# A change to a kernel

A Trainium2 kernel in raw Bass. Each change is traced through the code before it is run; then its result is given, and at the end why.

## The inputs

From the reference program:

~~~python
kernel_name = 'mk_adj_resnorm_d1_adj_r2_fb9445'
_drawn_inputs = setup_inputs
def setup_inputs(seed: int=0):
    np.random.seed(seed)
    _w = jnp.asarray
    def _rec_inputs():
        import jax
        import jax.numpy as jnp
        _gk = jax.random.key(seed)
        x = -9.806e-05 + 1 * jax.random.normal(jax.random.fold_in(_gk, 1), (4096, 64), jnp.float32)
        _w = (1.0 + jnp.arange(4096, dtype=jnp.float32)) ** (-0.5)
        _w = _w / _w.mean()
        _pij = jnp.clip(0.000488281 * _w[:, None] * _w[None, :], 0.0, 1.0)
        _a = jax.random.uniform(jax.random.fold_in(_gk, 2), (4096, 4096)) < _pij
        adj = _a.astype(jnp.int32)
        return (x, adj)
    x, adj = _rec_inputs()
    def _L0_gnn_setup():
        import jax, jax.numpy as jnp
        import numpy as np
        ALPHA = 0.2
        NEG_BIG = -9000000000000000.0
        key = jax.random.key(seed)
        k1, k2, k3, k4, k5 = jax.random.split(key, 5)
        N, M, F_in, F_out = (4096, 4096, 64, 64)
        item_embs = jax.random.normal(k1, (N, F_in), dtype=jnp.float32)
        entity_embs = jax.random.normal(k2, (M, F_in), dtype=jnp.float32)
        adj = jax.random.randint(k3, (N, M), 0, 2, dtype=jnp.int32)
        W = jax.random.normal(k4, (F_in, F_out), dtype=jnp.float32)
        a = jax.random.normal(k5, (2 * F_out, 1), dtype=jnp.float32)
        return {'item_embs': item_embs, 'entity_embs': entity_embs, 'adj': adj, 'W': W, 'a': a}
    _L0_gnn_all = _L0_gnn_setup()
    _L0_gnn_in = {k: v for k, v in _L0_gnn_all.items() if k in ('entity_embs', 'W', 'a')}
    del _L0_gnn_all
    return {'x': x, 'adj': adj, 'L0_gnn_entity_embs': _L0_gnn_in['entity_embs'], 'L0_gnn_W': _L0_gnn_in['W'], 'L0_gnn_a': _L0_gnn_in['a']}
def setup_inputs(seed=0):
    import zlib
    import numpy as np
    out = dict(_drawn_inputs(seed))
    spreads = {}
    factors = {}
    for name, (base, spread) in spreads.items():
        noise = np.random.default_rng([zlib.crc32(name.encode()), seed]).standard_normal(out[name].shape)
        drawn = base * np.exp(spread * noise) if base else spread * noise
        out[name] = jnp.asarray(drawn.astype(out[name].dtype))
    for name, factor in factors.items():
        out[name] = (out[name] * factor).astype(out[name].dtype)
    return out
~~~

## The kernel

This version passes the check below. Parts that the changes do not touch are left out, as marked.

~~~python
import numpy as np
import concourse.bass as bass
from concourse import mybir
from contextlib import ExitStack
P = 128
N, M, F = 4096, 4096, 64
SIZES = (4, 8, 8, 8, 4)
T = max(SIZES)
NG = len(SIZES)
TILE0 = [sum(SIZES[:g]) for g in range(NG)]
NT = N // P
NB = M // P
STEPS = NG * NB
PAIRS = STEPS // 2
GROUP_PAIRS = NB // 2
CHUNK = 4
CHUNKS = STEPS // CHUNK
LATE = NB // CHUNK - 1
RAWS = 5
RING = 44
SLOTS = 5
XS = 4
LAG = 3
CODES = 32
SPAN = 128.0
FLOOR = 100.0
LIFT = 40.0
LN2 = 0.6931471805599453
Q = 32
QUADS = P // Q
ALPHA = 0.2
CLEAR = 120.0
EPS = 1e-5
HIST_LAG = 3
HIST_END = 22
ACC_AT = 2
TURN_SUMS_AT = 5
TURN_BACK_AT = 10
ELU_AT = 14
SQUARE_AT = 21
HIST_COPY_AT = 23
SPREAD_AT = 24
DECODE_AT = 27
ROW_AT = 27
DROW_AT = 28
FEATURES_AT = 11
NONE_AT = (27, 29)
RESCALE_AT = 30
NONE = 40
FINISH_AT = {7: 0, 13: 1, 17: 2, 18: 3, 19: 4, 20: 5, 24: 6, 25: 7}
ROWS = N // 512
CODES_AT = 7
def attention_layernorm(nc, x, adj, ent_blocks, turned_in, weights_in, out):
    fp32, bf16, i32 = mybir.dt.float32, mybir.dt.bfloat16, mybir.dt.int32
    ALU, ACT, AX = mybir.AluOpType, mybir.ActivationFunctionType, mybir.AxisListType
    def rows(a, g):
        part = a[P * TILE0[g]:P * (TILE0[g] + SIZES[g]), :]
        return part.rearrange("(p t) m -> p t m", p=P)
    ctx = ExitStack()
    with ctx:
        def sb(name, shape, dt):
            return ctx.enter_context(nc.sbuf_tensor(name, shape, dt))
        def ps(name, shape, dt):
            return ctx.enter_context(nc.psum_tensor(name, shape, dt))
        def sem(name):
            return ctx.enter_context(nc.semaphore(name))
        raw = sb("raw", [P, RAWS, T, P * CHUNK], bf16)
        mask = sb("mask", [P, RING, P * T], bf16)
        pb = sb("pb", [P, N], fp32)
        ent_sb = sb("ent_sb", [P, NB, F], fp32)
        x_sb = sb("x_sb", [P, NT, F], fp32)
        wts = sb("wts", [P, SLOTS, P * T], fp32)
        xm = sb("xm", [P, XS, P * T], bf16)
        drow = sb("drow", [P, 2, P * T], bf16)
        codes = sb("codes", [P, NB, CODES], bf16)
        ident = sb("ident", [P, P], bf16)
# ... lines 77 to 87 left out
        qcol = sb("qcol", [P, NB], fp32)
        qneg = sb("qneg", [P, NB], fp32)
        place = sb("place", [P, NB], fp32)
        q_bend = sb("q_bend", [P, NB], fp32)
        q_bias = sb("q_bias", [P, NB], fp32)
# ... lines 93 to 99 left out
        shift = sb("shift", [P, 1], fp32)
# ... lines 101 to 104 left out
        qmin_neg = sb("qmin_neg", [P, 1], fp32)
        qinv = sb("qinv", [P, 1], fp32)
        qstep = sb("qstep", [P, 1], fp32)
        qbase = sb("qbase", [P, 1], fp32)
        key_slope = sb("key_slope", [P, 2], fp32)
        key_base = sb("key_base", [P, 1], fp32)
        base_diff = sb("base_diff", [P, 1], fp32)
        p_base = sb("p_base", [P, NT], fp32)
        empty = sb("empty", [P, NT], fp32)
        st = sb("st", [P, 4, T], fp32)
        dcol = sb("dcol", [P, T], bf16)
        ent_part = sb("ent_part", [P, F], fp32)
        minus_one = sb("minus_one", [P, 1], fp32)
# ... lines 118 to 126 left out
        offs = wts[:, 2, 0:NB * CODES].rearrange("p (b k) -> p b k", k=CODES)
        a_rep = wts[0:F, 4, 0:2 * P].rearrange("f (k m) -> f k m", k=2)
        hist_sb = acc_sb
        x_wa1 = mask[:, RING - 8:RING - 4, :].rearrange("p s n -> p (s n)").bitcast(fp32).rearrange("p (t f) -> p t f", f=F)
        pairs = [ps(f"pairs{i}", [P, 2, P * T], bf16) for i in range(2)]
        acc = [ps(f"acc{i}", [P, 512], fp32) for i in range(2)]
        hist = ps("hist", [P, 512], fp32)
        misc = ps("misc", [P, 512], fp32)
        row_ps = misc[:, :].bitcast(bf16)
        w_in = sem("w_in")
        ent_in = sem("ent_in")
# ... lines 138 to 160 left out
        p_rows = sem("p_rows")
# ... lines 162 to 165 left out
        shift_step = sem("shift_step")
        bias_done = sem("bias_done")
        part_done = sem("part_done")
        none_done = sem("none_done")
        none_mm = sem("none_mm")
        pair_mm = sem("pair_mm")
        act_mask_done = sem("act_mask_done")
        dve_mask_done = sem("dve_mask_done")
        hist_mm = sem("hist_mm")
        hist_copied = sem("hist_copied")
        spread_mm = sem("spread_mm")
        st_step = sem("st_step")
# ... lines 178 to 180 left out
        x_done = sem("x_done")
        z_done = sem("z_done")
        w_done = sem("w_done")
# ... lines 184 to 199 left out
        block = ctx.enter_context(nc.Block())
        def cols(g):
            return P * SIZES[g]
        def half(g):
            return SIZES[g] // 2
        def fourth(g):
            return -(-SIZES[g] // QUADS)
        def fourths(g):
            return [(k, t, min(fourth(g), SIZES[g] - t)) for k, t in enumerate(range(0, SIZES[g], fourth(g)))]
        def features_at(g, t):
            at = P * (t % half(g)) + F * (t // half(g))
            return slice(at, at + F)
        def none_half(g):
            return e[:, :, :].rearrange("p t f -> p (t f)")[:, 0:P * half(g)]
        def made_by(s):
            if s < 0:
                return GROUP_PAIRS
            first = NB - (RING - NB)
            return min(PAIRS, (s + RING) // 2 if s >= first else GROUP_PAIRS + GROUP_PAIRS * s // first)
        def by_dve(j):
            g, k = divmod(j, GROUP_PAIRS)
            return g == 0 and k in (13, 15) or g == 1 and k % 2 == 1 or g == 2 and k in (1, 4, 8, 12)
        def by_act(j):
            return j == GROUP_PAIRS - 1 or not by_dve(j)
        def mask_made(engine, j):
            if by_act(j):
                engine.wait_ge(act_mask_done, sum(by_act(k) for k in range(j + 1)))
            if by_dve(j):
                engine.wait_ge(dve_mask_done, sum(by_dve(k) for k in range(j + 1)))
        @block.sync
        def _(sp):
            sp.dma_start(w_sb[:, :], weights_in).then_inc(w_in, 16)
            sp.dma_start(ent_sb[:, :, :], ent_blocks).then_inc(ent_in, 16)
            sp.wait_ge(ent_in, 16)
            for g in range(NG):
                sp.dma_start(x_sb[:, TILE0[g]:TILE0[g] + SIZES[g], :], rows(x, g)).then_inc(x_in, 16)
            for g in range(NG):
                if g < NG - 1:
                    sp.wait_ge(y_done, g + 1)
                else:
                    sp.wait_ge(last_done, 1)
                sp.dma_start(rows(out, g), y[:, 0:SIZES[g], :]).then_inc(out_done, 16)
            sp.wait_ge(out_done, 16 * NG)
        @block.gpsimd
        def _(pool):
            def load(n):
                g, c = divmod(n, NB // CHUNK)
                if n >= RAWS:
                    pool.wait_ge(pair_mm, (n - RAWS + 1) * CHUNK // 2)
                first = CHUNK // 2 if n == LATE else CHUNK
                pool.dma_start(raw[:, n % RAWS, 0:SIZES[g], 0:P * first],
                               rows(adj, g)[:, :, P * CHUNK * c:P * (CHUNK * c + first)]).then_inc(adj_in[n % RAWS], 16)
                if n == LATE:
                    pool.dma_start(raw[:, n % RAWS, 0:SIZES[g], P * first:P * CHUNK],
                                   rows(adj, g)[:, :, P * (CHUNK * c + first):P * CHUNK * (c + 1)]).then_inc(late_in, 16)
            def deviation(g):
                n = SIZES[g]
                pool.wait_ge(var_done, g + 1)
                pool.tensor_tensor(rstd[:, 0:n], var[:, 0:n], mhalf[:, 0:n], ALU.pow).then_inc(rstd_done, 1)
            load(0)
            pool.iota(steps_k[:, :], [[1, CODES]], base=0, channel_multiplier=0,
                      allow_small_or_imprecise_dtypes=True).then_inc(iota_done, 1)
            pool.memset(ident[:, :], 0.0).then_inc(ident_done, 1)
            pool.memset(identf[:, :], 0.0).then_inc(ident_done, 1)
            pool.wait_ge(ident_done, 2)
            pool.affine_select(out=identf[:, :], in_=identf[:, :], compare_op=ALU.not_equal, fill=1.0,
                               base=0, pattern=[[-1, P]], channel_multiplier=1).then_inc(ident_done, 1)
            pool.affine_select(out=ident[:, :], in_=ident[:, :], compare_op=ALU.not_equal, fill=1.0,
                               base=0, pattern=[[-1, P]], channel_multiplier=1).then_inc(ident_done, 1)
            for n in range(1, RAWS):
                load(n)
            deviations = 0
            for n in range(RAWS, CHUNKS):
                load(n)
                if n == (NB * (deviations + 1) + 28 + RING) // CHUNK + RAWS - 1:
                    deviation(deviations)
                    deviations += 1
            for g in range(deviations, NG):
                deviation(g)
        @block.scalar
        def _(act):
            act.wait_ge(const_done, 2)
            act.activation(rstd[:, :], mhalf[:, :], ACT.Exp)
            def p_row(c):
                act.wait_ge(p_mm, c + 1)
                act.activation(pb[:, 512 * c:512 * c + 512], acc[c % 2][:, :], ACT.Copy, scale=1 - ALPHA).then_inc(p_rows, 1)
            def store_pair(j):
                i = 2 * j
                if not by_act(j):
                    return
                act.wait_ge(pair_mm, j + 1)
                if i >= RING:
                    act.wait_ge(x_done, (i - RING) // 2 + 1)
                n = cols(i // NB)
                k = 1 if by_dve(j) else 2
                act.activation(mask[:, i % RING:i % RING + k, 0:n], pairs[j % 2][:, 0:k, 0:n], ACT.Relu,
                               scale=2.0 ** LIFT).then_inc(act_mask_done, 1)
            def copy_hist(g):
                n = P * half(g)
                act.wait_ge(hist_mm, GROUP_PAIRS * (g + 1))
                if g >= 2:
                    act.wait_ge(turn_back_mm, g - 1)
                act.activation(hist_sb[:, 0:n], hist[:, 0:n], ACT.Copy).then_inc(hist_copied, 1)
            def weights(g, b):
                i = NB * g + b
                part = wts[:, i % SLOTS, 0:cols(g)]
                act.wait_ge(z_done, i + 1)
                act.activation(part, part, ACT.Exp, bias=q_bias[:, b:b + 1]).then_inc(w_done, 1)
            def elu(g):
                n = SIZES[g]
                act.wait_ge(att_done, g + 1)
                act.activation(e[:, 0:n, :], y[:, 0:n, :], ACT.Exp).then_inc(elu_done, 1)
            def features(g):
                act.wait_ge(turn_back_mm, g + 1)
                act.wait_ge(sums_taken, g + 1)
                if g:
                    act.wait_ge(out_done, 16 * g)
                for t in range(SIZES[g]):
                    ins = act.activation(y[:, t, :], misc[:, features_at(g, t)], ACT.Copy, scale=total[:, t:t + 1])
                ins.then_inc(feats_taken, 1)
            def rescale(g):
                act.wait_ge(rstd_done, g + 1)
                for t in range(SIZES[g]):
                    ins = act.activation(y[:, t, :], y[:, t, :], ACT.Copy, scale=rstd[:, t:t + 1])
                ins.then_inc(y_done, 1)
            def none_rows(g, k):
                n = P * half(g)
                if k:
                    act.wait_ge(none_mm, 2 * g + 1)
                elif g:
                    act.wait_ge(var_done, g)
                act.activation(none_half(g), drow[:, g % 2, n * k:n * k + n], ACT.Relu, scale=2.0 ** (1 - NONE),
                               bias=minus_one[:, :]).then_inc(none_done, 1)
            def squares(g):
                n = SIZES[g]
                act.wait_ge(centred, g + 1)
                act.activation(e[:, 0:n, :], y[:, 0:n, :], ACT.Square).then_inc(square_done, 1)
            def take_row(g):
                act.wait_ge(row_mm, g + 1)
                if g >= 2:
                    act.wait_ge(x_done, GROUP_PAIRS * (g - 1))
                act.activation(drow[:, g % 2, 0:cols(g)], row_ps[:, 0:cols(g)], ACT.Copy).then_inc(drow_done, 1)
            def take_acc(g):
                act.wait_ge(w_used, NB * (g + 1))
                if g:
                    act.wait_ge(turn_back_mm, g)
                act.wait_ge(spread_mm, min(g + 2, NG))
                rows_of_sums = Q * len(fourths(g))
                features_taken = act.activation(acc_sb[:, 0:P * half(g)], acc[0][:, 0:P * half(g)], ACT.Copy)
                if g + 1 < NG:
                    act.activation(wsum_sb[0:rows_of_sums, 0:P * fourth(g)], acc[1][0:rows_of_sums, 0:P * fourth(g)],
                                   ACT.Copy).then_inc(acc_free, 1)
                else:
                    features_taken.then_inc(acc_free, 1)
            for j in range(GROUP_PAIRS):
                store_pair(j)
                if j == CODES_AT:
                    act.wait_ge(offs_done, 2)
                    act.activation(codes[:, :, :], offs, ACT.Exp, bias=code_bias[:, :], scale=SPAN * LN2).then_inc(codes_done, 1)
                if j == GROUP_PAIRS - 2:
                    p_row(0)
            copy_hist(0)
            for c in range(1, ROWS):
                p_row(c)
            act.wait_ge(bias_done, 1)
            for g in range(NG):
                for b in range(NB):
                    s = NB * g + b
# ... lines 368 to 390 left out
        def _(dve):
            dve.memset(onesf[:, :], 1.0).then_inc(const_done, 1)
            dve.memset(mhalf[:, :], -0.5).then_inc(const_done, 1)
            dve.memset(code_bias[:, :], -FLOOR * LN2).then_inc(const_done, 1)
            dve.memset(minus_one[:, :], -1.0).then_inc(const_done, 1)
            dve.memset(share[:, :], M / P).then_inc(const_done, 1)
            dve.wait_ge(const_done, 1)
            dve.wait_ge(w_in, 16)
            dve.tensor_tensor(a_rep[:, :, :], onesf[0:F, :].unsqueeze(1).to_broadcast([F, 2, P]),
                              w_sb[:, 2 * F:2 * F + 2].unsqueeze(2).to_broadcast([F, 2, P]), ALU.mult).then_inc(rep_done, 1)
            dve.wait_ge(wa_mm, 1)
            dve.tensor_copy(wa_row[:, :, :], acc[0][:, 0:2 * F].rearrange("p (k f) -> p k f", f=F)).then_inc(wa_done, 1)
            dve.wait_ge(wa_done, 1)
            def q_columns():
                dve.wait_ge(ent_in, 16)
                dve.tensor_tensor(ent_wa2[:, :, :], ent_sb[:, :, :], wa_row[:, 1, :].unsqueeze(1).to_broadcast([P, NB, F]),
                                  ALU.mult).then_inc(qcol_step, 1)
                dve.wait_ge(qcol_step, 1)
                dve.tensor_reduce(qcol[:, :], ent_wa2[:, :, :], AX.X, ALU.add).then_inc(qcol_step, 1)
                dve.wait_ge(qcol_step, 2)
                dve.tensor_reduce(qm[:, 0:1], qcol[:, :], AX.X, ALU.max).then_inc(qm_done, 1)
                dve.tensor_scalar(qneg[:, :], qcol[:, :], -1.0, None, ALU.mult).then_inc(qcol_step, 1)
                dve.wait_ge(qcol_step, 3)
                dve.tensor_reduce(qm[:, 1:2], qneg[:, :], AX.X, ALU.max).then_inc(qm_done, 1)
                dve.tensor_scalar(q_bend[:, :], qcol[:, :], ALPHA - 1, None, ALU.mult)
            def q_scale():
                dve.wait_ge(qm_mm, 1)
                dve.tensor_reduce(q_two[:, :], misc[0:2, 0:P], AX.X, ALU.max).then_inc(q_two_done, 1)
                dve.wait_ge(q_two_done, 1)
                dve.wait_ge(ident_done, 3)
                dve.tensor_scalar(q_diag[:, :], identf[0:2, 0:2], q_two[:, :], None, ALU.mult).then_inc(q_diag_done, 1)
                dve.wait_ge(qg_mm, 1)
                dve.tensor_copy(qg[:, :], misc[:, P:P + 2]).then_inc(qg_done, 1)
                dve.wait_ge(qg_done, 1)
                dve.tensor_tensor(qabs[:, :], qg[:, 0:1], qg[:, 1:2], ALU.max)
                dve.tensor_tensor(qrange[:, :], qg[:, 0:1], qg[:, 1:2], ALU.add).then_inc(q_step, 1)
                dve.wait_ge(q_step, 1)
                dve.tensor_scalar(margin[:, :], qrange[:, :], 0.01, 1e-6, ALU.mult, ALU.add).then_inc(q_step, 1)
                dve.wait_ge(q_step, 2)
                dve.scalar_tensor_tensor(margin[:, :], qabs[:, :], 1e-4, margin[:, :], ALU.mult, ALU.add).then_inc(q_step, 1)
                dve.wait_ge(q_step, 3)
                dve.tensor_tensor(qmin_neg[:, :], qg[:, 1:2], margin[:, :], ALU.add)
                dve.scalar_tensor_tensor(qrange[:, :], margin[:, :], 2.0, qrange[:, :], ALU.mult, ALU.add).then_inc(q_step, 1)
                dve.wait_ge(q_step, 4)
                dve.tensor_scalar(qstep[:, :], qrange[:, :], 1.0 / (CODES * SPAN), None, ALU.mult)
                dve.tensor_scalar(qrange[:, :], qrange[:, :], 1.0 / CODES, None, ALU.mult).then_inc(q_step, 1)
                dve.wait_ge(q_step, 5)
                dve.reciprocal(qinv[:, :], qrange[:, :])
                dve.scalar_tensor_tensor(qbase[:, :], qstep[:, :], FLOOR - LIFT - 127.0, qmin_neg[:, :], ALU.mult,
                                         ALU.subtract).then_inc(q_step, 1)
                dve.wait_ge(q_step, 6)
                dve.tensor_scalar(key_slope[:, 0:1], qstep[:, :], -1.0, None, ALU.mult)
                dve.tensor_scalar(key_slope[:, 1:2], qstep[:, :], -ALPHA, None, ALU.mult)
                dve.tensor_scalar(place[:, :], qcol[:, :], qmin_neg[:, :], qinv[:, :], ALU.add, ALU.mult).then_inc(q_step, 1)
                dve.wait_ge(q_step, 7)
                dve.wait_ge(iota_done, 1)
                dve.tensor_tensor(offs, place[:, :].unsqueeze(2).to_broadcast([P, NB, CODES]),
                                  steps_k[:, :].unsqueeze(1).to_broadcast([P, NB, CODES]), ALU.subtract).then_inc(offs_done, 1)
                dve.wait_ge(offs_done, 1)
                dve.tensor_scalar(offs, offs, 1.0, None, ALU.min).then_inc(offs_done, 1)
                dve.tensor_scalar(steps_key[:, :], steps_k[:, :], SPAN, None, ALU.mult)
                for c in range(2):
                    dve.tensor_tensor(stack[:, c, :], identf[:, 2 * Q * c:2 * Q * c + Q], identf[:, 2 * Q * c + Q:2 * Q * c + 2 * Q],
                                      ALU.add).then_inc(stack_done, 1)
            def p_columns():
                dve.wait_ge(x_in, 16 * NG)
                dve.tensor_tensor(x_wa1[:, :, :], x_sb[:, :, :], wa_row[:, 0, :].unsqueeze(1).to_broadcast([P, NT, F]),
                                  ALU.mult).then_inc(pcol_step, 1)
                dve.wait_ge(pcol_step, 1)
                dve.tensor_reduce(pcol[:, :], x_wa1[:, :, :], AX.X, ALU.add).then_inc(pcol_step, 1)
                dve.wait_ge(pcol_step, 2)
                dve.tensor_reduce(p_top[:, :], pcol[:, :], AX.X, ALU.max).then_inc(p_top_done, 1)
            def p_highest():
                dve.wait_ge(p_top_mm, 1)
                dve.tensor_reduce(p_all[0:1, :], misc[0:1, 320:320 + P], AX.X, ALU.max).then_inc(p_all_done, 1)
            def find_shift():
                dve.wait_ge(p_all_mm, 1)
                dve.tensor_scalar(reach[:, :], misc[:, 448:449], qg[:, 0:1], 0.0, ALU.add, ALU.max).then_inc(shift_step, 1)
                dve.tensor_scalar(shift[:, :], qg[:, 0:1], ALPHA, CLEAR, ALU.mult, ALU.add).then_inc(shift_step, 1)
                dve.wait_ge(shift_step, 2)
                dve.scalar_tensor_tensor(shift[:, :], reach[:, :], 1 - ALPHA, shift[:, :], ALU.mult, ALU.add).then_inc(shift_step, 1)
                dve.wait_ge(shift_step, 3)
                dve.tensor_scalar(q_bias[:, :], qcol[:, :], shift[:, :], None, ALU.subtract).then_inc(bias_done, 1)
                dve.tensor_tensor(base_diff[:, :], shift[:, :], qbase[:, :], ALU.subtract).then_inc(shift_step, 1)
                dve.scalar_tensor_tensor(key_base[:, :], qbase[:, :], -ALPHA, shift[:, :], ALU.mult, ALU.add).then_inc(shift_step, 1)
                dve.wait_ge(shift_step, 5)
                dve.tensor_scalar(p_base[:, :], pcol[:, :], ALPHA - 1, base_diff[:, :], ALU.mult, ALU.add).then_inc(shift_step, 1)
            def decode(g):
                m = SIZES[g]
                s = slice(TILE0[g], TILE0[g] + m)
                n = 7 * g
                found = misc[:, 0:CODES * m].rearrange("p (t k) -> p t k", k=CODES)
                key_of = lambda a: a[:, 0:m, :]
                dve.wait_ge(spread_mm, g + 1)
                dve.scalar_tensor_tensor(key_of(above), found, 0.0, steps_key[:, :].unsqueeze(1).to_broadcast([P, m, CODES]),
                                         ALU.is_gt, ALU.mult).then_inc(st_step, 1)
                dve.wait_ge(st_step, n + 1)
                dve.scalar_tensor_tensor(key_of(above), found.bitcast(i32), 2.0 ** -23, key_of(above), ALU.mult,
                                         ALU.add).then_inc(st_step, 1)
                dve.wait_ge(st_step, n + 2)
                dve.tensor_reduce(st[:, 3, 0:m].rearrange("p (c r) -> p r c", c=2),
                                  key_of(above).rearrange("p (r c) k -> p r c k", c=2), AX.X, ALU.max).then_inc(st_step, 1)
                dve.wait_ge(st_step, n + 3)
                if g == 0:
                    dve.wait_ge(shift_step, 6)
                dve.scalar_tensor_tensor(st[:, 0, 0:m], st[:, 3, 0:m], key_slope[:, 0:1], p_base[:, s], ALU.mult,
                                         ALU.add).then_inc(st_step, 1)
                dve.tensor_scalar(st[:, 1, 0:m], st[:, 3, 0:m], key_slope[:, 1:2], key_base[:, :], ALU.mult,
                                  ALU.add).then_inc(st_step, 1)
                dve.tensor_scalar(empty[:, s], st[:, 3, 0:m], 1.0, None, ALU.is_le).then_inc(st_step, 1)
                dve.wait_ge(st_step, n + 6)
                dve.tensor_tensor(st[:, 2, 0:m], st[:, 0, 0:m], st[:, 1, 0:m], ALU.min).then_inc(st_step, 1)
                dve.wait_ge(st_step, n + 7)
                if g:
                    dve.wait_ge(row_mm, g)
                dve.scalar_tensor_tensor(dcol[:, 0:m], empty[:, s], 2.0 ** NONE, st[:, 2, 0:m], ALU.mult,
                                         ALU.max).then_inc(d_done, 1)
            def take_row(g):
                dve.wait_ge(row_mm, g + 1)
                dve.tensor_copy(drow[:, g % 2, 0:cols(g)], row_ps[:, 0:cols(g)]).then_inc(drow_done, 1)
            def store_pair(j):
                i = 2 * j
                if not by_dve(j):
                    return
                dve.wait_ge(pair_mm, j + 1)
                if i >= RING:
                    dve.wait_ge(x_done, (i - RING) // 2 + 1)
                n = cols(i // NB)
                k = 1 if by_act(j) else 0
                dve.tensor_scalar(mask[:, i % RING + k:i % RING + 2, 0:n], pairs[j % 2][:, k:2, 0:n], 2.0 ** LIFT, 0.0,
                                  ALU.mult, ALU.max).then_inc(dve_mask_done, 1)
            def masked(j):
                i = 2 * j
                g, n = i // NB, cols(i // NB)
                mask_made(dve, j)
                dve.wait_ge(drow_done, g + 1)
                if i >= XS:
                    dve.wait_ge(z_done, i - XS + 2)
                dve.tensor_tensor(xm[:, i % XS:i % XS + 2, 0:n], mask[:, i % RING:i % RING + 2, 0:n],
                                  drow[:, g % 2, 0:n].unsqueeze(1).to_broadcast([P, 2, n]), ALU.min).then_inc(x_done, 1)
            def exponents(g, b):
                i, n = NB * g + b, cols(g)
                if i >= SLOTS:
                    dve.wait_ge(w_used, i - SLOTS + 1)
                dve.wait_ge(x_done, i // 2 + 1)
                dve.scalar_tensor_tensor(wts[:, i % SLOTS, 0:n], pb[:, P * TILE0[g]:P * TILE0[g] + n], q_bend[:, b:b + 1],
                                         xm[:, i % XS, 0:n], ALU.max, ALU.add).then_inc(z_done, 1)
            fin = [0]
            def fin_wait():
                dve.wait_ge(fin_step, fin[0])
            def fin_inc(ins):
                fin[0] += 1
                ins.then_inc(fin_step, 1)
            def totals(g, sums):
                k, c, n = len(fourths(g)), fourth(g), SIZES[g]
                order = lambda a: a.rearrange("p (k c) -> p k c", c=c)
                dve.wait_ge(turn_sums_mm, g + 1)
                dve.reciprocal(order(total[:, 0:n]), sums[:, 0:QUADS * c].rearrange("p (c k) -> p k c", k=QUADS)[:, 0:k, :]
                               ).then_inc(sums_taken, 1)
            def finish(g, part):
                n = SIZES[g]
                y_g, e_g, x_gr = y[:, 0:n, :], e[:, 0:n, :], x_sb[:, TILE0[g]:TILE0[g] + n, :]
                spread = lambda a: a[:, 0:n].unsqueeze(2).to_broadcast([P, n, F])
                if part == 0:
                    totals(g, misc if g + 1 < NG else hist)
                elif part == 1:
                    dve.wait_ge(feats_taken, g + 1)
                    dve.tensor_tensor(y_g, y_g, x_gr, ALU.add).then_inc(att_done, 1)
                elif part == 2:
                    dve.wait_ge(att_done, g + 1)
                    dve.wait_ge(elu_done, g + 1)
                    fin_inc(dve.scalar_tensor_tensor(y_g, y_g, 0.0, x_gr, ALU.max, ALU.add))
                elif part == 3:
                    fin_wait()
                    fin_inc(dve.scalar_tensor_tensor(y_g, e_g, 1.0, y_g, ALU.min, ALU.add))
                elif part == 4:
                    fin_wait()
                    fin_inc(dve.tensor_reduce(mean[:, 0:n], y_g, AX.X, ALU.add))
                elif part == 5:
                    fin_wait()
                    dve.scalar_tensor_tensor(y_g, spread(mean), -1.0 / F, y_g, ALU.mult, ALU.add).then_inc(centred, 1)
                elif part == 6:
                    dve.wait_ge(square_done, g + 1)
                    fin_inc(dve.tensor_reduce(var[:, 0:n], e_g, AX.X, ALU.add))
                elif part == 7:
                    fin_wait()
                    dve.tensor_scalar(var[:, 0:n], var[:, 0:n], 1.0 / F, EPS, ALU.mult, ALU.add).then_inc(var_done, 1)
                else:
                    dve.wait_ge(centred, g + 1)
                    dve.wait_ge(rstd_done, g + 1)
                    dve.tensor_tensor(y_g, y_g, spread(rstd), ALU.mult).then_inc(last_done, 1)
            def finish_last():
# ... lines 583 to 598 left out
                dve.wait_ge(centred, NG)
                dve.tensor_tensor(e_g, y_g, y_g, ALU.mult).then_inc(square_done, 1)
                for part in (6, 7, 8):
                    finish(g, part)
            def entity_part(k):
                f = slice(0, Q) if k == 0 else slice(Q, F)
                dve.tensor_reduce(ent_part[:, f], ent_sb[:, :, f].rearrange("p b f -> p f b"), AX.X, ALU.add).then_inc(part_done, 1)
            q_columns()
            q_scale()
            p_columns()
            p_highest()
            find_shift()
            for j in range(GROUP_PAIRS):
                store_pair(j)
                if by_dve(j):
                    entity_part(j // (GROUP_PAIRS - 1))
            decode(0)
            take_row(0)
            masked(0)
            dve.wait_ge(p_rows, 1)
            for g in range(NG):
                for b in range(NB):
                    s = NB * g + b
                    for j in range(made_by(s - 2), made_by(s - 1)):
                        store_pair(j)
                    if g and b in FINISH_AT:
                        finish(g - 1, FINISH_AT[b])
                    if g + 1 < NG and b == DECODE_AT:
                        decode(g + 1)
                    exponents(g, b)
                    if s == 2:
                        dve.wait_ge(p_rows, ROWS)
                    if b % 2 == 0 and s + 2 < STEPS:
                        masked(s // 2 + 1)
            finish_last()
        @block.tensor
        def _(pe):
            pe.wait_ge(w_in, 16)
            pe.wait_ge(rep_done, 1)
            for k in range(2):
                ins = pe.matmul(acc[0][:, F * k:F * k + F], a_rep[:, k, :], w_sb[:, 0:F], start=True, stop=True)
            ins.then_inc(wa_mm, 1)
            def q_highest():
                pe.wait_ge(qm_done, 2)
                pe.wait_ge(ident_done, 3)
                pe.matmul(misc[0:2, 0:P], qm[:, :], identf[:, :], start=True, stop=True).then_inc(qm_mm, 1)
            def q_to_all():
                pe.wait_ge(q_diag_done, 1)
                pe.matmul(misc[:, P:P + 2], onesf[0:2, :], q_diag[:, :], start=True, stop=True).then_inc(qg_mm, 1)
            def p_row(c):
                pe.wait_ge(pcol_step, 2)
                if c >= 2:
                    pe.wait_ge(p_rows, c - 1)
                for t in range(4):
                    ins = pe.transpose(acc[c % 2][:, P * t:P * t + P], pcol[:, 4 * c + t:4 * c + t + 1].to_broadcast([P, P]), identf[:, :])
                ins.then_inc(p_mm, 1)
            def p_highest():
                pe.wait_ge(p_top_done, 1)
                pe.matmul(misc[0:1, 320:320 + P], p_top[:, :], identf[:, :], start=True, stop=True).then_inc(p_top_mm, 1)
            def p_to_all():
                pe.wait_ge(p_all_done, 1)
                pe.matmul(misc[:, 448:449], onesf[0:1, :], p_all[0:1, :], start=True, stop=True).then_inc(p_all_mm, 1)
            def turn_pair(j):
                n = 2 * j // CHUNK
                pe.wait_ge(adj_in[n % RAWS], 16 * (n // RAWS + 1))
                if j == GROUP_PAIRS - 1:
                    pe.wait_ge(late_in, 16)
                if j >= 2:
                    mask_made(pe, j - 2)
                for k in range(2):
                    i = 2 * j + k
                    at = P * (i % CHUNK)
                    for t in range(SIZES[i // NB]):
                        ins = pe.transpose(pairs[j % 2][:, k, P * t:P * t + P], raw[:, n % RAWS, t, at:at + P], ident[:, :])
                ins.then_inc(pair_mm, 1)
            def add_hist(j):
                g, pair = divmod(j, GROUP_PAIRS)
                n = P * half(g)
                mask_made(pe, j)
                if j == 0:
                    pe.wait_ge(codes_done, 1)
                if g and pair == 0:
                    pe.wait_ge(hist_copied, g)
                for k in range(2):
                    i = 2 * j + k
                    for c in range(2):
                        to = Q * (2 * c + k)
                        ins = pe.matmul(hist[to:to + Q, 0:n], codes[:, i % NB, :], mask[:, i % RING, n * c:n * c + n],
                                        start=(pair == 0), stop=(pair == GROUP_PAIRS - 1))
                ins.then_inc(hist_mm, 1)
            def spread_hist(g):
                pe.wait_ge(hist_copied, g + 1)
                pe.wait_ge(stack_done, 2)
                if g == 0:
                    pe.wait_ge(shift_step, 3)
                if g >= 2:
                    pe.wait_ge(feats_taken, g - 1)
                for r in range(half(g)):
                    ins = pe.matmul(misc[:, 2 * CODES * r:2 * CODES * r + 2 * CODES], hist_sb[:, P * r:P * r + P],
                                    stack[:, :, :].rearrange("p c k -> p (c k)"), start=True, stop=True)
                ins.then_inc(spread_mm, 1)
            def make_row(g):
                pe.wait_ge(d_done, g + 1)
                for t in range(SIZES[g]):
                    ins = pe.transpose(row_ps[:, P * t:P * t + P], dcol[:, t:t + 1].to_broadcast([P, P]), ident[:, :])
                ins.then_inc(row_mm, 1)
            def weigh(g, b):
                i = NB * g + b
# ... lines 707 to 750 left out
            def turn_back(g):
                if g + 1 < NG:
                    pe.wait_ge(sums_taken, g + 1)
                else:
                    pe.wait_ge(acc_free, NG)
                    pe.wait_ge(drow_done, NG)
                for t in range(half(g)):
                    ins = pe.transpose(misc[:, P * t:P * t + P], acc_sb[:, P * t:P * t + P], identf[:, :])
                ins.then_inc(turn_back_mm, 1)
            hists = [0]
            def hist_to(pair):
                while hists[0] < pair:
                    add_hist(hists[0])
                    hists[0] += 1
# ... lines 765 to 808 left out
def kernel(x, adj, L0_gnn_entity_embs, L0_gnn_W, L0_gnn_a):
# ... lines 810 to 815 left out
    ent_blocks = ent.reshape(NB, P, F).transpose(1, 0, 2)
# ... lines 817 to 821 left out
    args = {k: nc.dram_tensor(f"{k}_dram", v.shape, mybir.dt.from_np(v.dtype), kind="ExternalInput").ap()
            for k, v in arrays.items()}
    out = nc.dram_tensor("out_dram", (N, F), mybir.dt.float32, kind="ExternalOutput").ap()
# ... lines 825 to 828 left out
~~~

## The check

Each version is built for the chip and then run in the instruction-level simulator with its race detector on. The run must end, and the outputs must be finite and agree with the reference within bounds. A version can fail by a data race, a semaphore race, a deadlock, NaN or inf, wrong values, a read of memory that it has not written, or a refusal by the build. The simulator fills memory that was never written with NaN and refuses most reads of bytes that still belong to an earlier tile.

## Change 1, to the kernel above

~~~diff
--- before.py
+++ after.py
@@ -21,15 +21,17 @@
 SLOTS = 5
 XS = 4
 LAG = 3
+TURNED = 4
 CODES = 32
 SPAN = 128.0
 FLOOR = 100.0
-LIFT = 40.0
 LN2 = 0.6931471805599453
 Q = 32
 QUADS = P // Q
 ALPHA = 0.2
 CLEAR = 120.0
+LEVELS = 84
+ONE = 48
 EPS = 1e-5
 HIST_LAG = 3
 HIST_END = 22
@@ -52,6 +54,7 @@
 CODES_AT = 7
 def attention_layernorm(nc, x, adj, ent_blocks, turned_in, weights_in, out):
     fp32, bf16, i32 = mybir.dt.float32, mybir.dt.bfloat16, mybir.dt.int32
+    fp8, u8, u16, i16 = mybir.dt.float8e3, mybir.dt.uint8, mybir.dt.uint16, mybir.dt.int16
     ALU, ACT, AX = mybir.AluOpType, mybir.ActivationFunctionType, mybir.AxisListType
     def rows(a, g):
         part = a[P * TILE0[g]:P * (TILE0[g] + SIZES[g]), :]
@@ -64,13 +67,13 @@
             return ctx.enter_context(nc.psum_tensor(name, shape, dt))
         def sem(name):
             return ctx.enter_context(nc.semaphore(name))
-        raw = sb("raw", [P, RAWS, T, P * CHUNK], bf16)
-        mask = sb("mask", [P, RING, P * T], bf16)
+        raw = sb("raw", [P, RAWS, T, P * CHUNK], fp8)
+        mask = sb("mask", [P, RING // 2, P * T], u16)
         pb = sb("pb", [P, N], fp32)
         ent_sb = sb("ent_sb", [P, NB, F], fp32)
         x_sb = sb("x_sb", [P, NT, F], fp32)
         wts = sb("wts", [P, SLOTS, P * T], fp32)
-        xm = sb("xm", [P, XS, P * T], bf16)
+        xm = sb("xm", [P, XS // 2, P * T], u16)
         drow = sb("drow", [P, 2, P * T], bf16)
         codes = sb("codes", [P, NB, CODES], bf16)
         ident = sb("ident", [P, P], bf16)
@@ -111,6 +114,14 @@
         base_diff = sb("base_diff", [P, 1], fp32)
         p_base = sb("p_base", [P, NT], fp32)
         empty = sb("empty", [P, NT], fp32)
+        level = sb("level", [P, T], i16)
+        span = sb("span", [P, 1], fp32)
+        span_inv = sb("span_inv", [P, 1], fp32)
+        unit = sb("unit", [P, 1], fp32)
+        p_scale = sb("p_scale", [P, 1], fp32)
+        q_scaled = sb("q_scaled", [P, 1], fp32)
+        level_of = sb("level_of", [P, 1], fp32)
+        x_wa1 = sb("x_wa1", [P, NT, F], fp32)
         st = sb("st", [P, 4, T], fp32)
         dcol = sb("dcol", [P, T], bf16)
         ent_part = sb("ent_part", [P, F], fp32)
@@ -127,8 +138,7 @@
         offs = wts[:, 2, 0:NB * CODES].rearrange("p (b k) -> p b k", k=CODES)
         a_rep = wts[0:F, 4, 0:2 * P].rearrange("f (k m) -> f k m", k=2)
         hist_sb = acc_sb
-        x_wa1 = mask[:, RING - 8:RING - 4, :].rearrange("p s n -> p (s n)").bitcast(fp32).rearrange("p (t f) -> p t f", f=F)
-        pairs = [ps(f"pairs{i}", [P, 2, P * T], bf16) for i in range(2)]
+        pairs = [ps(f"pairs{i}", [P, P * T], bf16) for i in range(TURNED)]
         acc = [ps(f"acc{i}", [P, 512], fp32) for i in range(2)]
         hist = ps("hist", [P, 512], fp32)
         misc = ps("misc", [P, 512], fp32)
@@ -169,8 +179,7 @@
         none_done = sem("none_done")
         none_mm = sem("none_mm")
         pair_mm = sem("pair_mm")
-        act_mask_done = sem("act_mask_done")
-        dve_mask_done = sem("dve_mask_done")
+        mask_done = sem("mask_done")
         hist_mm = sem("hist_mm")
         hist_copied = sem("hist_copied")
         spread_mm = sem("spread_mm")
@@ -216,21 +225,22 @@
                 return GROUP_PAIRS
             first = NB - (RING - NB)
             return min(PAIRS, (s + RING) // 2 if s >= first else GROUP_PAIRS + GROUP_PAIRS * s // first)
-        def by_dve(j):
-            g, k = divmod(j, GROUP_PAIRS)
-            return g == 0 and k in (13, 15) or g == 1 and k % 2 == 1 or g == 2 and k in (1, 4, 8, 12)
-        def by_act(j):
-            return j == GROUP_PAIRS - 1 or not by_dve(j)
+        def slot(j):
+            return j % (RING // 2)
         def mask_made(engine, j):
-            if by_act(j):
-                engine.wait_ge(act_mask_done, sum(by_act(k) for k in range(j + 1)))
-            if by_dve(j):
-                engine.wait_ge(dve_mask_done, sum(by_dve(k) for k in range(j + 1)))
+            engine.wait_ge(mask_done, j + 1)
+        def half_of(pair_tile, dtype, k, at, n):
+            return pair_tile[:, at:at + n].bitcast(dtype).rearrange("p (n h) -> p n h", h=2)[:, :, k]
+        def load_entities(engine, k):
+            src = ent_blocks.rearrange("(p h) (r c) f -> h c p r f", h=2, c=2)
+            for c in range(2):
+                dst = ent_sb[c * P // 2:(c + 1) * P // 2, :, :].rearrange("p (r h) f -> p r h f", h=2)
+                engine.dma_start(dst[:, :, k, :], src[k, c]).then_inc(ent_in, 16)
         @block.sync
         def _(sp):
             sp.dma_start(w_sb[:, :], weights_in).then_inc(w_in, 16)
-            sp.dma_start(ent_sb[:, :, :], ent_blocks).then_inc(ent_in, 16)
-            sp.wait_ge(ent_in, 16)
+            load_entities(sp, 0)
+            sp.wait_ge(ent_in, 64)
             for g in range(NG):
                 sp.dma_start(x_sb[:, TILE0[g]:TILE0[g] + SIZES[g], :], rows(x, g)).then_inc(x_in, 16)
             for g in range(NG):
@@ -278,22 +288,21 @@
                 deviation(g)
         @block.scalar
         def _(act):
+            load_entities(act, 1)
             act.wait_ge(const_done, 2)
             act.activation(rstd[:, :], mhalf[:, :], ACT.Exp)
             def p_row(c):
                 act.wait_ge(p_mm, c + 1)
-                act.activation(pb[:, 512 * c:512 * c + 512], acc[c % 2][:, :], ACT.Copy, scale=1 - ALPHA).then_inc(p_rows, 1)
+                if c == 0:
+                    act.wait_ge(bias_done, 3)
+                act.activation(pb[:, 512 * c:512 * c + 512], acc[c % 2][:, :], ACT.Copy, scale=p_scale[:, :]).then_inc(p_rows, 1)
             def store_pair(j):
                 i = 2 * j
-                if not by_act(j):
-                    return
                 act.wait_ge(pair_mm, j + 1)
                 if i >= RING:
                     act.wait_ge(x_done, (i - RING) // 2 + 1)
                 n = cols(i // NB)
-                k = 1 if by_dve(j) else 2
-                act.activation(mask[:, i % RING:i % RING + k, 0:n], pairs[j % 2][:, 0:k, 0:n], ACT.Relu,
-                               scale=2.0 ** LIFT).then_inc(act_mask_done, 1)
+                act.copy(mask[:, slot(j), 0:n].bitcast(i32), pairs[j % TURNED][:, 0:n].bitcast(i32)).then_inc(mask_done, 1)
             def copy_hist(g):
                 n = P * half(g)
                 act.wait_ge(hist_mm, GROUP_PAIRS * (g + 1))
@@ -304,7 +313,7 @@
                 i = NB * g + b
                 part = wts[:, i % SLOTS, 0:cols(g)]
                 act.wait_ge(z_done, i + 1)
-                act.activation(part, part, ACT.Exp, bias=q_bias[:, b:b + 1]).then_inc(w_done, 1)
+                act.activation(part, part, ACT.Exp, bias=q_bias[:, b:b + 1], scale=unit[:, :]).then_inc(w_done, 1)
             def elu(g):
                 n = SIZES[g]
                 act.wait_ge(att_done, g + 1)
@@ -361,7 +370,7 @@
             copy_hist(0)
             for c in range(1, ROWS):
                 p_row(c)
-            act.wait_ge(bias_done, 1)
+            act.wait_ge(bias_done, 3)
             for g in range(NG):
                 for b in range(NB):
                     s = NB * g + b
@@ -402,7 +411,7 @@
             dve.tensor_copy(wa_row[:, :, :], acc[0][:, 0:2 * F].rearrange("p (k f) -> p k f", f=F)).then_inc(wa_done, 1)
             dve.wait_ge(wa_done, 1)
             def q_columns():
-                dve.wait_ge(ent_in, 16)
+                dve.wait_ge(ent_in, 64)
                 dve.tensor_tensor(ent_wa2[:, :, :], ent_sb[:, :, :], wa_row[:, 1, :].unsqueeze(1).to_broadcast([P, NB, F]),
                                   ALU.mult).then_inc(qcol_step, 1)
                 dve.wait_ge(qcol_step, 1)
@@ -412,7 +421,6 @@
                 dve.tensor_scalar(qneg[:, :], qcol[:, :], -1.0, None, ALU.mult).then_inc(qcol_step, 1)
                 dve.wait_ge(qcol_step, 3)
                 dve.tensor_reduce(qm[:, 1:2], qneg[:, :], AX.X, ALU.max).then_inc(qm_done, 1)
-                dve.tensor_scalar(q_bend[:, :], qcol[:, :], ALPHA - 1, None, ALU.mult)
             def q_scale():
                 dve.wait_ge(qm_mm, 1)
                 dve.tensor_reduce(q_two[:, :], misc[0:2, 0:P], AX.X, ALU.max).then_inc(q_two_done, 1)
@@ -436,7 +444,7 @@
                 dve.tensor_scalar(qrange[:, :], qrange[:, :], 1.0 / CODES, None, ALU.mult).then_inc(q_step, 1)
                 dve.wait_ge(q_step, 5)
                 dve.reciprocal(qinv[:, :], qrange[:, :])
-                dve.scalar_tensor_tensor(qbase[:, :], qstep[:, :], FLOOR - LIFT - 127.0, qmin_neg[:, :], ALU.mult,
+                dve.scalar_tensor_tensor(qbase[:, :], qstep[:, :], FLOOR - 127.0, qmin_neg[:, :], ALU.mult,
                                          ALU.subtract).then_inc(q_step, 1)
                 dve.wait_ge(q_step, 6)
                 dve.tensor_scalar(key_slope[:, 0:1], qstep[:, :], -1.0, None, ALU.mult)
@@ -473,12 +481,22 @@
                 dve.tensor_scalar(q_bias[:, :], qcol[:, :], shift[:, :], None, ALU.subtract).then_inc(bias_done, 1)
                 dve.tensor_tensor(base_diff[:, :], shift[:, :], qbase[:, :], ALU.subtract).then_inc(shift_step, 1)
                 dve.scalar_tensor_tensor(key_base[:, :], qbase[:, :], -ALPHA, shift[:, :], ALU.mult, ALU.add).then_inc(shift_step, 1)
+                dve.scalar_tensor_tensor(span[:, :], qmin_neg[:, :], ALPHA, shift[:, :], ALU.mult, ALU.add).then_inc(shift_step, 1)
                 dve.wait_ge(shift_step, 5)
                 dve.tensor_scalar(p_base[:, :], pcol[:, :], ALPHA - 1, base_diff[:, :], ALU.mult, ALU.add).then_inc(shift_step, 1)
+                dve.wait_ge(shift_step, 7)
+                dve.reciprocal(span_inv[:, :], span[:, :]).then_inc(shift_step, 1)
+                dve.tensor_scalar(unit[:, :], span[:, :], 1.0 / (3 * LEVELS), None, ALU.mult).then_inc(bias_done, 1)
+                dve.wait_ge(shift_step, 8)
+                dve.tensor_scalar(p_scale[:, :], span_inv[:, :], (1 - ALPHA) * 3 * LEVELS, None, ALU.mult).then_inc(bias_done, 1)
+                dve.tensor_scalar(q_scaled[:, :], span_inv[:, :], (ALPHA - 1) * 3 * LEVELS, None, ALU.mult).then_inc(shift_step, 1)
+                dve.tensor_scalar(level_of[:, :], span_inv[:, :], float(LEVELS), None, ALU.mult).then_inc(shift_step, 1)
+                dve.wait_ge(shift_step, 9)
+                dve.tensor_scalar(q_bend[:, :], qcol[:, :], q_scaled[:, :], None, ALU.mult).then_inc(shift_step, 1)
             def decode(g):
                 m = SIZES[g]
                 s = slice(TILE0[g], TILE0[g] + m)
-                n = 7 * g
+                n = 8 * g
                 found = misc[:, 0:CODES * m].rearrange("p (t k) -> p t k", k=CODES)
                 key_of = lambda a: a[:, 0:m, :]
                 dve.wait_ge(spread_mm, g + 1)
@@ -492,33 +510,24 @@
                                   key_of(above).rearrange("p (r c) k -> p r c k", c=2), AX.X, ALU.max).then_inc(st_step, 1)
                 dve.wait_ge(st_step, n + 3)
                 if g == 0:
-                    dve.wait_ge(shift_step, 6)
+                    dve.wait_ge(shift_step, 11)
                 dve.scalar_tensor_tensor(st[:, 0, 0:m], st[:, 3, 0:m], key_slope[:, 0:1], p_base[:, s], ALU.mult,
                                          ALU.add).then_inc(st_step, 1)
                 dve.tensor_scalar(st[:, 1, 0:m], st[:, 3, 0:m], key_slope[:, 1:2], key_base[:, :], ALU.mult,
                                   ALU.add).then_inc(st_step, 1)
-                dve.tensor_scalar(empty[:, s], st[:, 3, 0:m], 1.0, None, ALU.is_le).then_inc(st_step, 1)
+                dve.tensor_scalar(empty[:, s], st[:, 3, 0:m], 1.0, 2.0 ** NONE, ALU.is_le, ALU.mult).then_inc(st_step, 1)
                 dve.wait_ge(st_step, n + 6)
                 dve.tensor_tensor(st[:, 2, 0:m], st[:, 0, 0:m], st[:, 1, 0:m], ALU.min).then_inc(st_step, 1)
                 dve.wait_ge(st_step, n + 7)
+                dve.tensor_scalar(level[:, 0:m], st[:, 2, 0:m], level_of[:, :], LEVELS + 1.0, ALU.mult, ALU.min).then_inc(st_step, 1)
+                dve.wait_ge(st_step, n + 8)
                 if g:
                     dve.wait_ge(row_mm, g)
-                dve.scalar_tensor_tensor(dcol[:, 0:m], empty[:, s], 2.0 ** NONE, st[:, 2, 0:m], ALU.mult,
+                dve.scalar_tensor_tensor(dcol[:, 0:m], level[:, 0:m], 3.0 / ONE, empty[:, s], ALU.mult,
                                          ALU.max).then_inc(d_done, 1)
             def take_row(g):
                 dve.wait_ge(row_mm, g + 1)
                 dve.tensor_copy(drow[:, g % 2, 0:cols(g)], row_ps[:, 0:cols(g)]).then_inc(drow_done, 1)
-            def store_pair(j):
-                i = 2 * j
-                if not by_dve(j):
-                    return
-                dve.wait_ge(pair_mm, j + 1)
-                if i >= RING:
-                    dve.wait_ge(x_done, (i - RING) // 2 + 1)
-                n = cols(i // NB)
-                k = 1 if by_act(j) else 0
-                dve.tensor_scalar(mask[:, i % RING + k:i % RING + 2, 0:n], pairs[j % 2][:, k:2, 0:n], 2.0 ** LIFT, 0.0,
-                                  ALU.mult, ALU.max).then_inc(dve_mask_done, 1)
             def masked(j):
                 i = 2 * j
                 g, n = i // NB, cols(i // NB)
@@ -526,15 +535,14 @@
                 dve.wait_ge(drow_done, g + 1)
                 if i >= XS:
                     dve.wait_ge(z_done, i - XS + 2)
-                dve.tensor_tensor(xm[:, i % XS:i % XS + 2, 0:n], mask[:, i % RING:i % RING + 2, 0:n],
-                                  drow[:, g % 2, 0:n].unsqueeze(1).to_broadcast([P, 2, n]), ALU.min).then_inc(x_done, 1)
+                dve.tensor_tensor(xm[:, j % (XS // 2), 0:n], mask[:, slot(j), 0:n], drow[:, g % 2, 0:n], ALU.mult).then_inc(x_done, 1)
             def exponents(g, b):
                 i, n = NB * g + b, cols(g)
                 if i >= SLOTS:
                     dve.wait_ge(w_used, i - SLOTS + 1)
                 dve.wait_ge(x_done, i // 2 + 1)
                 dve.scalar_tensor_tensor(wts[:, i % SLOTS, 0:n], pb[:, P * TILE0[g]:P * TILE0[g] + n], q_bend[:, b:b + 1],
-                                         xm[:, i % XS, 0:n], ALU.max, ALU.add).then_inc(z_done, 1)
+                                         half_of(xm[:, i // 2 % (XS // 2), :], u8, b % 2, 0, n), ALU.max, ALU.add).then_inc(z_done, 1)
             fin = [0]
             def fin_wait():
                 dve.wait_ge(fin_step, fin[0])
@@ -608,10 +616,8 @@
             p_columns()
             p_highest()
             find_shift()
-            for j in range(GROUP_PAIRS):
-                store_pair(j)
-                if by_dve(j):
-                    entity_part(j // (GROUP_PAIRS - 1))
+            for k in range(2):
+                entity_part(k)
             decode(0)
             take_row(0)
             masked(0)
@@ -619,8 +625,6 @@
             for g in range(NG):
                 for b in range(NB):
                     s = NB * g + b
-                    for j in range(made_by(s - 2), made_by(s - 1)):
-                        store_pair(j)
                     if g and b in FINISH_AT:
                         finish(g - 1, FINISH_AT[b])
                     if g + 1 < NG and b == DECODE_AT:
@@ -663,13 +667,12 @@
                 pe.wait_ge(adj_in[n % RAWS], 16 * (n // RAWS + 1))
                 if j == GROUP_PAIRS - 1:
                     pe.wait_ge(late_in, 16)
-                if j >= 2:
-                    mask_made(pe, j - 2)
-                for k in range(2):
-                    i = 2 * j + k
-                    at = P * (i % CHUNK)
-                    for t in range(SIZES[i // NB]):
-                        ins = pe.transpose(pairs[j % 2][:, k, P * t:P * t + P], raw[:, n % RAWS, t, at:at + P], ident[:, :])
+                if j >= TURNED:
+                    mask_made(pe, j - TURNED)
+                i = 2 * j
+                at = P * (i % CHUNK)
+                for t in range(SIZES[i // NB]):
+                    ins = pe.transpose(pairs[j % TURNED][:, P * t:P * t + P], raw[:, n % RAWS, t, at:at + 2 * P].bitcast(bf16), ident[:, :])
                 ins.then_inc(pair_mm, 1)
             def add_hist(j):
                 g, pair = divmod(j, GROUP_PAIRS)
@@ -683,7 +686,7 @@
                     i = 2 * j + k
                     for c in range(2):
                         to = Q * (2 * c + k)
-                        ins = pe.matmul(hist[to:to + Q, 0:n], codes[:, i % NB, :], mask[:, i % RING, n * c:n * c + n],
+                        ins = pe.matmul(hist[to:to + Q, 0:n], codes[:, i % NB, :], half_of(mask[:, slot(j), :], fp8, k, n * c, n),
                                         start=(pair == 0), stop=(pair == GROUP_PAIRS - 1))
                 ins.then_inc(hist_mm, 1)
             def spread_hist(g):
~~~

### Trace

1. The hunks, in order.
- Constants: `LIFT` goes; `TURNED`=4, `LEVELS`=84 and `ONE`=48 arrive, with fp8/u8/u16/i16 names.
- SBUF: `raw` becomes fp8, `mask` 22 u16 slots, `xm` 2 u16 slots. `level`, `span`, `span_inv`, `unit`, `p_scale`, `q_scaled`, `level_of` and a separate `x_wa1` are new.
- PSUM: `pairs` becomes 4 tiles of [128,1024] bf16.
- Semaphores: one `mask_done` replaces two.
- Loads: entities arrive through four DMAs on SP and ACT; `ent_in` waits become 64.
- ACT: `p_row` scales by `p_scale` and waits `bias_done` 3; `store_pair` is an int32 copy; the Exp takes `unit`.
- DVE: `find_shift` grows, `decode` has 8 steps, `store_pair` goes, `masked` multiplies, `exponents` reads bytes.
- PE: one transpose per two blocks; `add_hist` reads bytes.

2. Space. `raw` falls from 40 to 20 KiB, `mask` from 88 to 44 KiB, `xm` from 8 to 4 KiB. `x_wa1` adds 8 KiB. SBUF shrinks. PSUM holds 4 one-bank pair tiles plus `acc` (2), `hist` and `misc`, eight banks, as before.

3. Does the packed layout match the entities? `at` is 0 or 256 bytes; `raw[..., at:at + 2 * P].bitcast(bf16)` gives 128 two-byte columns, so partition m, byte h holds column 256j+2m+h. `load_entities` reads `ent_blocks[2p+h, 2r+c]`, entity 256r+2(64c+p)+h, into partition 64c+p, block 2r+h. For j=0, m=64, h=1 both sides give 129. For j=15, m=127, h=1 both give 4095. The layouts agree. No printed line reads `turned_in`.

4. Entity increments: 2 DMAs on each queue give 4×16=64. Both `q_columns` and SP wait for the full 64, so no partial count is relied on. The GpSimd load casts int32 to fp8, and the Trainium skill's DMA page ties casts to that queue.

5. Byte values. In e3m4, 1.0 is 0x30=48=`ONE`. A word is 0, 0x0030, 0x3000 or 0x3030. `masked` multiplies by level·3/48: 12336·84/16=64764=0xFCFC, bytes 252 each. For 85, each byte is 255 and the word 65535. There is no carry, and the product is below 2^24. `drow` values level/16 need 7 bits, exact in bf16. An empty row gives 0·2^40=0.

6. Are levels in 0..85? `span` is shift+0.2·qmin_neg, the largest possible st[1], giving level 84. The least st is shift−0.8·pmax−qmax, about 120, positive. xm·unit is level·span/84, so d is quantised. It is common to all neighbours of a row and cancels in the normalisation. With q and p near 64 in standard deviation, span is about 600 and a step about 7; a row's highest neighbour stays far above e^-120.

7. Is the rest of the exponent consistent? `pb` carries (1−α)·252/span, `q_bend` carries (α−1)·252/span, and Exp multiplies by span/252. The scales cancel. `FLOOR - 127.0` in `qbase` follows the lost lift: key is 128·place+27, and 27·qstep is removed again. Codes below 2^-126 shift the key by a few `qstep` only. For a nonempty row the key stays at least about 27, above the 1.0 test.

8. `shift_step` order: reach 1, shift 2 and 3, base_diff 4, key_base 5, span 6, p_base 7, span_inv 8, q_scaled 9, level_of 10, q_bend 11. The reciprocal waits 7 (span is 6). Readers of `span_inv` wait 8. `q_bend` waits 9. `decode(0)` waits 11, before `exponents`. `bias_done` counts q_bias, unit, p_scale as 3, and ACT waits 3 before reading them.

9. `st_step`: above 1, 2; maximum 3; three ops to 6; min 7; level 8. `n = 8 * g` and the wait n+8 precede the `dcol` write. This closes.

10. Mask ring. Pair j uses slot j%22. At j=22 `store_pair` waits `x_done` 1, so `masked(0)` has read slot 0. `masked(0)` itself needed `drow_done`, which needed the histogram of group 0, so PE has read it too. At j=79 the wait is `x_done` 58, and masked(57) used slot 13, as does 79.

11. Pair banks. Turn j=4 waits `mask_done` 1, so ACT has read bank 0. Turn 79 waits 76, and pair 75 shares bank 3. The removed DVE store took its `pair_mm` and `x_done` waits; ACT keeps `pair_mm` for every pair and `x_done` from pair 22 on.

12. xm ring: `masked(2)` has i=4 and waits `z_done` 2, after exponents 0 and 1 read slot 0. At j=79 it waits 156, covering steps 154 and 155 of pair 77. `exponents` waits `x_done` i//2+1.

13. Does ACT's `p_row(0)` waiting on `bias_done` hang? It comes after `store_pair(14)`. `find_shift` needs `p_all_mm`, from PE, and no printed step before it needs ACT. In the earlier kernel DVE stored pair 13 only after `find_shift`, and turn 15 needed that pair, so PE reached `p_to_all` before turn 15. Turns up to 14 need masks up to 10 only. Where PE calls `p_row(2)`, which waits `p_rows` 1, is left out; the printed lines show no cycle.

14. Is the int32 copy exact? `act.copy(mask.bitcast(i32), pairs.bitcast(i32))` moves words up to 0x30303030, 26 significant bits. The skill's ScalarE page gives fp32 internal compute. If the integers were converted, low 48 with the top byte set would round to 64, spoiling hub rows, where adjacency is dense. The Trainium skill, on VectorE, also records reinterpreting bf16 as INT32 as a copy of the same bytes. For a same-dtype ScalarE copy it does not say whether bits are converted. This stays open, and is the main risk. The operand itself is legal: a 4-byte read of PSUM and write to SBUF.

15. PE transposes of 0x0030 as bf16 carry subnormals. The PSUM page describes transposes as writing the input dtype uncast; the outputs are aligned pairs of 128 elements, each landing at its own address. `add_hist` streams fp8 with a 2-byte step against bf16 codes: n is at most 512, one bank.

16. Weighing. Ordering, counts, layout and scales close on printed lines. The riskiest access is the int32 copy in `store_pair`. Its ordering closes on `act.wait_ge(pair_mm, j + 1)`, while its exactness rests on a plain copy keeping equal-dtype bits. If it does not, overflow or wrong values follow in hub rows. With no printed line proving a fault, a pass is forecast with moderate confidence.

Verdict before the run: it passes the check (chance of passing: 60 in 100).

### Result

The version passed the check. It also gave the right result on a Trainium2 chip.

## Why change 1 passed

A near version failed with a data race:

~~~text
RaceCondition: Single-core race (core 0)
READ(p_scale) without proper synchronization with prior op WRITE(p_scale) which is DVE instruction #48, but this READ is only synchronized with DVE instructions through #47.
Prior Instruction I-977 : DVE TensorScalarPtr wait:S[shift_step]>=8 out=[dt.float32@p_scale_set:[[1, 128], [1, 1]]] in=[dt.float32@span_inv_set:[[1, 128], [1, 1]], 201.60000000000002] op0=AluOpType.mult reverse0=False op1=AluOpType.bypass reverse1=False apply_transpose=False is_tensor_scalar_addr=False is_scalar_tensor_tensor=False is_tensor_tensor_scan=False negate_second_output=False  update:S[bias_done]++1
[cut]
~~~

From that version to this one:

~~~diff
--- before.py
+++ after.py
@@ -295,5 +295,5 @@
                 act.wait_ge(p_mm, c + 1)
                 if c == 0:
-                    act.wait_ge(bias_done, 2)
+                    act.wait_ge(bias_done, 3)
                 act.activation(pb[:, 512 * c:512 * c + 512], acc[c % 2][:, :], ACT.Copy, scale=p_scale[:, :]).then_inc(p_rows, 1)
             def store_pair(j):
~~~

The easiest place to break was the first `p_row`. Its `act.activation(... scale=p_scale[:, :])` on ACT reads a column that DVE writes late in `find_shift`.

`bias_done` gets three increments, in DVE code order:
- `q_bias`: 1
- `unit`: 2
- `p_scale`: 3

The last of these runs behind `dve.wait_ge(shift_step, 8)`. `act.wait_ge(bias_done, 3)` under `if c == 0` therefore holds ACT until `p_scale` is complete, and the later `p_row` calls follow on the same queue.

The near version waited for 2, which the write of `unit` already satisfies. Its message says so: the write of `p_scale` is DVE instruction #48 (I-977, multiplier 201.6 = 0.8·252, `update:S[bias_done]++1`), while the read is synchronized only through #47. The line before `dve.wait_ge(shift_step, 8)` is the `unit` write, so #47 is likely that one.

The deciding rule comes from the code and the message: where one wait on the producer's semaphore is to order the read, the awaited value must include the increment attached to the write that is read, to a later compute instruction or drain of the same engine, or one that this engine issues behind a wait or drain covering the write. The Trainium skill's PSUM page adds that engine-attached updates fire on completion. What the near version would do on a chip is not run; this version gave the right result there.

The trace in hindsight. The forecast was right. Step 8 decided it: it counts `q_bias`, `unit`, `p_scale` as 3 and has ACT wait for 3.

Step 13 is false in "no printed step before it needs ACT". `q_columns` waits for `ent_in` 64, and 32 of that comes from `load_entities(act, 1)`. It is harmless, since ACT issues those loads first.

Step 4 takes the int32 source of `adj` from lines of `kernel` left out, and step 13 leaves PE's call order to left-out lines.

Step 14's doubt about the int32 copy and step 15's about subnormal bf16 words are settled for these inputs by the chip result; a simulator pass alone would not have done it.

To carry over. When a semaphore gains increments for new scalar columns, number its increments in the producer's order and check that each consumer's wait reaches the one attached to the column it reads, the earliest reader first.
